# A change to a kernel

A Trainium2 kernel in Tile for eight cores. Each change is traced through the code before it is run; then its result is given, and at the end why.

## The inputs

From the reference program:

~~~python
kernel_name = 'mk_recurrent_d1_jaxref_r2_12dc44'
~~~

The reference program's inputs, by name, type and shape, before any split over the cores:

~~~text
L0_attn_x: bfloat16 [4, 1024, 1024]
L0_attn_qkv_w: bfloat16 [3072, 1024]
L0_attn_qkv_norm_w: bfloat16 [1024]
L0_attn_proj_w: bfloat16 [1024, 1024]
L0_attn_proj_norm_w: bfloat16 [1024]
L0_attn_norm_w: bfloat16 [1024]
L0_attn_s: bfloat16 [16]
L0_ffn_weight: bfloat16 [1024, 1024]
L0_ffn_bias: bfloat16 [1024]
~~~

## The kernel

This version passes the check below. Parts that the changes do not touch are left out, as marked.

~~~python
import concourse.bass as bass
from concourse import mybir
from concourse.libnrt import (
    PhysicalAddress,
    get_dma_mask_from_physical,
    logical_to_physical_core_id,
)
from concourse.kernels.custom_comms.operand import DstId, remote_transfer
from concourse.masks import make_identity
F32 = mybir.dt.float32
BF = mybir.dt.bfloat16
U16 = mybir.dt.uint16
# ... lines 13 to 16 left out
EPS32 = 1.1920928955078125e-07
NSTEP = 8
def input_shard_spec():
    hg = ("core_b", "hbm")
    return {
        "L0_attn_x": ("core_a", None, None),
        "L0_attn_proj_w": (hg, None),
        "L0_attn_norm_w": (hg,),
        "L0_attn_proj_norm_w": (hg,),
        "L0_attn_s": (hg,),
        "L0_ffn_weight": (hg, None),
        "L0_ffn_bias": (hg,),
# ... lines 29 to 36 left out
def _split(me, dsts, total):
    per, taken, out = total // len(dsts), 0, []
    for d in dsts:
        free = get_dma_mask_from_physical(me, d) & ~taken
        mine = [e for e in range(16) if free >> e & 1][:per]
        assert len(mine) == per
        m = sum(1 << e for e in mine)
        taken |= m
        out.append(m)
    return out
def kernel(tc, ins, outs):
    with tc.manual_schedule():
        _body(tc, ins, outs)
def _body(tc, ins, outs):
    nc = tc.nc
    x = ins["L0_attn_x"]
    qkv_w = ins["L0_attn_qkv_w"]
    proj_w = ins["L0_attn_proj_w"]
    ffn_w = ins["L0_ffn_weight"]
    out = outs[0]
    V, S, G, T = nc.vector, nc.scalar, nc.gpsimd, nc.tensor
    pools = []
    def pool(**kw):
        p = tc.tile_pool(**kw)
        pools.append(p)
        return p.__enter__()
    const = pool(name="const", bufs=1)
    wpool = pool(name="wpool", bufs=1)
    xin = pool(name="xin", bufs=1)
    hpool = pool(name="hpool", bufs=2)
    small = pool(name="small", bufs=4)
    zpool = pool(name="zpool", bufs=2)
# ... lines 69 to 76 stand in the diff
        return const.tile(shape, dt, name=name)
    wn = [(wtmp if j < 3 else wkeep).tile([128, 2, 1024], BF, name="wn%d" % j) for j in range(5)]
    ffn_v = ffn_w[:, :].rearrange("(a p) d -> p a d", p=128)
    nc.scalar.dma_start(out=wn[3][:, 0, :], in_=ffn_v[:, 0, :])
    s_row = sb([1, 4], BF, "s_row")
    nc.scalar.dma_start(out=s_row[:], in_=ins["L0_attn_s"][:].unsqueeze(0))
    vec = sb([12, 128], BF, "vec")
    nc.scalar.dma_start(out=vec[0:8, :], in_=ins["L0_attn_qkv_norm_w"][:].rearrange("(k p) -> k p", p=128))
    nc.scalar.dma_start(out=vec[8:10, :], in_=ins["L0_attn_norm_w"][:].rearrange("(k p) -> k p", p=128))
    nc.scalar.dma_start(out=vec[10:12, :], in_=ins["L0_attn_proj_norm_w"][:].rearrange("(k p) -> k p", p=128))
    bias_bc = sb([128, 256], BF, "bias_bc")
    hg = nc.sync.partition_id() % 4
    xt = {}
    def load_x(rnd, bb):
        t = xin.tile([128, 1024], BF, name="xt%d" % bb)
        nc.sync.dma_start(out=t[:], in_=x[bb, bass.ds(hg * 128 + rnd * 512, 128), :])
        xt[rnd, bb] = t
    def load_qkv(j):
        nc.sync.dma_start(out=wn[j][:],
                          in_=qkv_w[bass.ds(hg * 256 + j * 1024, 256), :].rearrange("(a p) d -> p a d", p=128))
    load_x(0, 0)
    nc.sync.dma_start(out=wn[3][:, 1, :], in_=ffn_v[:, 1, :])
    load_qkv(0)
    load_qkv(1)
    load_x(0, 1)
    load_qkv(2)
    nc.sync.dma_start(out=bias_bc[:], in_=ins["L0_ffn_bias"][:].partition_broadcast(128))
    bg_v = nc.vector.partition_id() // 4
    bg_s = nc.scalar.partition_id() // 4
    ones = sb([128, 128], F32, "ones")
    V.memset(ones[:], 1.0)
    onesb = sb([128, 128], BF, "onesb")
    V.memset(onesb[:], 1.0)
    mhalf = sb([128, 4], F32, "mhalf")
    V.memset(mhalf[:], -0.5)
    ident = sb([128, 128], BF, "ident")
    make_identity(nc, ident[:])
    iota_t = sb([128, 128], F32, "iota_t")
    G.iota(iota_t[:], pattern=[[1, 128]], base=0, channel_multiplier=0, allow_small_or_imprecise_dtypes=True)
    diff = sb([128, 128], F32, "diff")
    G.iota(diff[:], pattern=[[1, 128]], base=0, channel_multiplier=-1, allow_small_or_imprecise_dtypes=True)
# ... lines 118 to 123 stand in the diff
    yall = [sb([128, 4, 520], BF, "yall%d" % c) for c in range(LAST)]
    yl = [sb([128, 4, 264], BF, "yl%d" % bb) for bb in range(2)]
    dpool = pool(name="dpool", bufs=1, space=bass.MemoryType.DRAM)
    obuf = [dpool.tile([4, 128, 1024], BF, name="obuf%d" % c) for c in range(LAST)]
    ol = [sb([128, 8, 256], BF, "ol%d" % bb) for bb in range(2)]
    groups = [list(range(8))]
    nsem = [3, 2 * NSTEP, NSTEP + 1, NSTEP + 1, 3 + 4 + 2 * (NSTEP + 1)]
    col = tc.collective(
        replica_groups=groups, sems=sum(nsem),
        shared_outs=[t[:] for t in mall] + [t[:] for h in hT for t in h] + [t[:] for t in yall + yl + obuf + ol])
    cc = col.__enter__()
    free_sems = list(cc.sems)
    def take(n):
        r = free_sems[:n]
        del free_sems[:n]
        return r
    sem_m = take(3)
    sem_h = [take(2) for c in range(NSTEP)]
    sem_y = take(NSTEP + 1)
    sem_o = take(NSTEP + 1)
    unsettled = {}
    def sent(key, slot, n, src):
        unsettled[key] = (slot, n, src)
    def settle(key):
        if key in unsettled:
            slot, n, src = unsettled.pop(key)
            cc.wait_inc(slot, n, acquire_for_writing=[src], block_collective=True)
    def mean_send(i, src):
        (slot,) = take(1)
        inc = cc.remote_dma_broadcast_einops(mall[i][:], src, remote_sem=sem_m[i], repeat="R p f -> S p R f", local_sem=slot)
        sent(("m", i), slot, nc.gpsimd.remote_dma_broadcast_local_sem_inc, src)
        cc.wait_inc(sem_m[i], inc, acquire=[mall[i][:]])
    def group_send(key, src, dst_of, sem_of):
        (slot,) = take(1)
        for arm in tc.SwitchCoreId([ET.Pool], n=256):
            r, phys = _peers(arm)
            me, g0 = phys[r], r - r % 4
            dsts = phys[g0:g0 + 4]
            tr = []
            for d, m in zip(dsts, _split(me, dsts, 16)):
                pa = PhysicalAddress.from_phys(d)
                tr.append(remote_transfer(dst_ids=[DstId(rid=pa.rid, pnc=pa.pnc)], dma_engine_mask=m,
                                          remote_sem=sem_of(r % 4).sem, src=src, dst=dst_of(r % 4)))
            cc.remote_dma_fused(tr, local_sem=slot)
        sent(key, slot, 16, src)
    def ln_stats(rnd, bb):
        st = small.tile([128, 2, 6], F32, name="st")
        for i in range(2):
# ... lines 172 to 183 stand in the diff
        V.tensor_scalar(out=h[:], in0=xt[rnd, bb][:], scalar1=mv[:, 0:1], scalar2=ap[:, 0:1],
                        op0=ALU.subtract, op1=ALU.mult)
        hs = hpool.tile([128, 1028], BF, name="hsend")
        ic = small.tile([128, 2], F32, name="xic")
        V.tensor_scalar(out=ic[:, 0:1], in0=ap[:, 1:2], scalar1=a[:, 0:1], scalar2=ap[:, 0:1], op0=ALU.mult, op1=ALU.mult)
        V.tensor_copy(out=hs[:, 1024:1025], in_=ic[:, 0:1])
        V.tensor_tensor(out=hs[:, 1025:1026], in0=ic[:, 0:1], in1=hs[:, 1024:1025], op=ALU.subtract)
# ... lines 191 to 197 stand in the diff
    def send_h(rnd, bb, hs):
        group_send(("h", rnd, bb), hs[:], lambda g: hT[g + 4 * rnd][bb][:], lambda g: sem_h[g + 4 * rnd][bb])
        for g in range(4):
            cc.wait_inc(sem_h[g + 4 * rnd][bb], 4, acquire=[hT[g + 4 * rnd][bb][:]])
    wq = wpool.tile([128, 8, 256], BF, name="wq")
    wkv = wpool.tile([128, 8, 512], BF, name="wkv")
    wf = wpool.tile([128, 8, 256], BF, name="wf")
    wp = wpool.tile([128, 8, 256], BF, name="wp")
    wT = [wq[:], wkv[:, :, 0:256], wkv[:, :, 256:512], wf[:], wp[:]]
    wabs = {}
    def w_and(j):
        t = wkeep.tile([128, 1024], BF, name="wabs", bufs=2)
        V.tensor_scalar(out=t[:].bitcast(U16), in0=wn[j][:, bass.ds(bg_v, 1), :].rearrange("p a d -> p (a d)").bitcast(U16),
                        scalar1=0x7FFF, scalar2=None, op0=ALU.bitwise_and)
        wabs[j] = t
    def w_sum(j, dst, first, last):
        for i in range(8):
# ... lines 215 to 221 stand in the diff
    def w_ev(j, a, ps, eng):
        dst = wT[j][:, :, a * 128:(a + 1) * 128]
        if eng is S:
            S.copy(out=dst, in_=ps[:])
        else:
            V.tensor_copy(out=dst, in_=ps[:])
    def z_act(z, w, inv):
        S.activation(out=z, in_=w, func=AF.Copy, scale=inv, bias=192.0)
    def z_dve(z, w, inv):
        V.tensor_scalar(out=z, in0=w, scalar1=inv, scalar2=192.0, op0=ALU.mult, op1=ALU.add)
    def z_low(z):
        V.tensor_scalar(out=z, in0=z, scalar1=-192.0, scalar2=-1.0, op0=ALU.add, op1=ALU.max)
    def z_high(w, z):
        V.tensor_scalar(out=w, in0=z, scalar1=1.0, scalar2=None, op0=ALU.min)
    def z_high_nw(w, z, nw):
        for k in range(8):
            V.tensor_scalar(out=w[:, k, :], in0=z[:, k, :], scalar1=1.0, scalar2=nw[:, k:k + 1], op0=ALU.min, op1=ALU.mult)
    def new_z():
        return zpool.tile([128, 8, 512], BF, name="z")
    def mean_in2(i):
        ps = psS.tile([128, 16], F32, name="sc")
        T.matmul(ps[:], lhsT=ones[0:1, :], rhs=mall[i][:].rearrange("p r f -> p (r f)"), start=True, stop=True)
        tot = sb([128, 2], F32, "tot%d" % i)
        V.tensor_reduce(out=tot[:], in_=ps[:].rearrange("p (r f) -> p f r", f=2), axis=AX.X, op=ALU.add)
        return tot
    def mean_in(i, lo):
        T.matmul(pacc[:, lo:lo + 16], lhsT=ones[0:1, :], rhs=mall[i][:].rearrange("p r f -> p (r f)"), start=True, stop=True)
# ... lines 249 to 368 stand in the diff
                T.matmul(ps[:, p, bb * 128:(bb + 1) * 128], lhsT=wT[j][:, k, p * 128:(p + 1) * 128],
                         rhs=htv(c, bb, k), start=k == 0, stop=k == 7)
    def q_ev(c, ps):
        qb = QB[c % 2]
        pv = ps[:].rearrange("q p (b t) -> q (p b) t", b=2)
        qv = qb[:].rearrange("q p b h t -> q (p b) h t")
        V.tensor_copy(out=qv[0:64, :, 0, :], in_=pv[0:64])
        S.copy(out=qv[64:128, :, 1, :], in_=pv[64:128])
        ql = work.tile([128, 2, 2, 128], BF, name="ql")
        V.tensor_tensor(out=ql[:], in0=ps[:].rearrange("q p (b t) -> q p b t", b=2),
                        in1=lamq[:].unsqueeze(2).to_broadcast([128, 2, 2, 128]), op=ALU.mult)
        st["ql", c] = ql
    def k_ev(c, ps):
        kt = work.tile([128, 2, 256], BF, name="kt")
        S.copy(out=kt[:], in_=ps[:])
        st["kt", c] = kt
    def tok_mm(c, j, ps, bb):
        for k in range(8):
            T.matmul(ps[:, bb, :], lhsT=htv(c, bb, k), rhs=wT[j][:, k, :], start=k == 0, stop=k == 7)
    def v_ev(c, ps):
        vp = VP[c % 2]
        vv = bass.AP(vp.tensor, vp[:].offset, [vp[:].ap[0], [256, 4], [192, 2], [1, 64]])
        S.copy(out=vv, in_=ps[:].rearrange("q b (p h e) -> q (b p) h e", p=2, h=2))
    def scores(c):
        last = c == NSTEP - 1
        qb, kt = QB[c % 2], st["kt", c]
        sps = []
        for bb in range(2):
            ps = psS.tile([128, 4, 128], F32, name="sc")
            for p in range(2):
                T.matmul(ps[:, 2 * p:2 * p + 2, :], lhsT=kt[:, p, bb * 128:(bb + 1) * 128],
# ... lines 400 to 406 stand in the diff
        st["pr"] = []
        for bb in range(2):
            pm = work.tile([128, 4, 128], BF, name="pm", bufs=3)
            V.tensor_tensor(out=pm[:], in0=sps[bb][:], in1=mask[:], op=ALU.mult)
            st["pr"].append(pm)
        if not last:
            kr = work.tile([128, 2, 4, 64], BF, name="kr")
            V.tensor_tensor(out=kr[:], in0=kps[:, 0:4, :].rearrange("q (b p) (h d) -> q b (p h) d", b=2, h=2),
                            in1=lamr[:].unsqueeze(1).unsqueeze(3).to_broadcast([128, 2, 4, 64]), op=ALU.mult)
            st["kr"] = kr
    def ops_mm(c, bbs=(0, 1)):
        pr, vp, ql, sbd = st["pr"], VP[c % 2], st["ql", c], SB[(c + 1) % 2]
        if 0 in bbs:
            st["ops"] = psO.tile([128, 2, 2, 128], F32, name="ops")
        ops = st["ops"]
        for bb in bbs:
            for p in range(2):
                for h in range(2):
                    T.matmul(ops[:, p, bb, :], lhsT=vp[:, bb, 2 * p + h, :], rhs=pr[bb][:, 2 * p + h, :],
                             start=h == 0, stop=(h == 1 and c == 0))
                if c > 0:
                    T.matmul(ops[:, p, bb, :], lhsT=sbd[:, bb, p, :], rhs=ql[:, p, bb, :], start=False, stop=True)
    def kv_mm(c):
        vp, kr = VP[c % 2], st["kr"]
        kvp = psO.tile([128, 2, 2, 128], F32, name="kvps")
        for bb in range(2):
            for p in range(2):
                rhs = bass.AP(vp.tensor, vp[:].offset + bb * 512 + p * 256, [vp[:].ap[0], [192, 2], [1, 64]])
                T.matmul(kvp[:, bb, p, :], lhsT=kr[:, bb, 2 * p:2 * p + 2, :].rearrange("q h d -> q (h d)"),
                         rhs=rhs, start=True, stop=True)
        st["kvp"] = kvp
    def y_scale(c):
        ops = st["ops"]
        ysend = work.tile([128, 520], BF, name="ysend", bufs=4)
        sq = work.tile([128, 2, 2, 128], BF, name="sq")
        S.activation(out=sq[:], in_=ops[:], func=AF.Square)
        for p in range(2):
            V.tensor_scalar(out=ysend[:, p * 256:(p + 1) * 256], in0=ops[:, p, :, :].rearrange("q b t -> q (b t)"),
                            scalar1=nwy[:, p:p + 1], scalar2=None, op0=ALU.mult)
        st["ysend"], st["sq"] = ysend, sq
    def y_scale_last(bb):
        ops = st["ops"]
        ysend = work.tile([128, 264], BF, name="ysl", bufs=2)
        sq = work.tile([128, 2, 128], BF, name="sql", bufs=2)
        S.activation(out=sq[:], in_=ops[:, :, bb, :], func=AF.Square)
        for p in range(2):
            V.tensor_scalar(out=ysend[:, p * 128:(p + 1) * 128], in0=ops[:, p, bb, :],
                            scalar1=nwy[:, p:p + 1], scalar2=None, op0=ALU.mult)
        return ysend, sq
    def stats_last(bb, ysend, sq):
        sps = psS.tile([128, 2], F32, name="sc")
        for p in range(2):
            T.matmul(sps[:], lhsT=sq[:, p, :], rhs=stw[:, p, :], start=p == 0, stop=p == 1)
        V.tensor_copy(out=ysend[:, 256:258], in_=sps[:])
        V.tensor_tensor(out=ysend[:, 258:260], in0=sps[:], in1=ysend[:, 256:258], op=ALU.subtract)
# ... lines 462 to 465 left out
    def kv_add(c):
        s_new, kvp = S32[c % 2], st["kvp"]
        for hh in range(2):
# ... lines 469 to 472 left out
            else:
                V.tensor_tensor(out=s_new[sl], in0=kvs, in1=st["dec"][sl], op=ALU.add)
    def kv_post(c):
        s_new, sb_new = S32[c % 2], SB[c % 2]
        for hh in range(2):
            sl = slice(64 * hh, 64 * hh + 64)
            G.tensor_copy(out=sb_new[sl, :, :, 64 * hh:64 * hh + 64], in_=s_new[sl])
        dec = small.tile([128, 2, 2, 64], F32, name="dec", bufs=2)
        G.tensor_tensor(out=dec[:], in0=s_new[:], in1=lamT[:].unsqueeze(1).unsqueeze(3).to_broadcast([128, 2, 2, 64]),
                        op=ALU.mult)
        st["dec"] = dec
    def stats_mm(c):
        sq = st["sq"]
        sps = psS.tile([128, 2, 2], F32, name="sc")
        for bb in range(2):
            for p in range(2):
                T.matmul(sps[:, bb, :], lhsT=sq[:, p, bb, :], rhs=stw[:, p, :], start=p == 0, stop=p == 1)
        spf = sps[:].rearrange("q b s -> q (b s)")
        ysend = st["ysend"]
        V.tensor_copy(out=ysend[:, 512:516], in_=spf)
        V.tensor_tensor(out=ysend[:, 516:520], in0=spf, in1=ysend[:, 512:516], op=ALU.subtract)
    def send_y(c):
        settle(("y", c - 2))
        group_send(("y", c), st["ysend"][:], lambda g: yall[c][:, g, :], lambda g: sem_y[c])
        cc.wait_inc(sem_y[c], 16, acquire=[yall[c][:]])
    gs = {}
    def ffn_ev(c, ps):
        fs = small.tile([128, 2], F32, name="fs")
        for bb in range(2):
            V.tensor_scalar(out=fs[:, bb:bb + 1], in0=hT[c][bb][:, 1024:1025], scalar1=1.0, scalar2=None, op0=ALU.mult)
            V.scalar_tensor_tensor(out=fs[:, bb:bb + 1], in0=hT[c][bb][:, 1025:1026], scalar=fs[:, bb:bb + 1],
                                   in1=meff[:, 1:2], op0=ALU.add, op1=ALU.mult)
        zf = work.tile([128, 2, 256], F32, name="zf")
        for bb in range(2):
            V.scalar_tensor_tensor(out=zf[:, bb, :], in0=ps[:, bb, :], scalar=fs[:, bb:bb + 1], in1=bias_bc[:],
                                   op0=ALU.mult, op1=ALU.add)
        g = work.tile([128, 2, 256], BF, name="g", bufs=6)
        S.activation(out=g[:], in_=zf[:], func=AF.Silu)
        gs[c] = g
    def rr_chain(c, ya, lo, nb):
        ss = small.tile([128, 2 * nb], F32, name="ss%d" % nb)
        V.tensor_reduce(out=ss[:], in_=ya[:, :, lo:lo + 4 * nb].rearrange("q g (l f) -> q f g l", l=2), axis=AX.XY, op=ALU.add)
        sv_ = ss[:].rearrange("q (b s) -> q b s", s=2)
        r1 = small.tile([128, nb], F32, name="r1%d" % nb)
        V.tensor_scalar(out=r1[:], in0=sv_[:, :, 0], scalar1=cst[:, 2:3], scalar2=1e-6 * EPS32, op0=ALU.mult, op1=ALU.add)
        r2 = small.tile([128, nb], F32, name="r2%d" % nb)
        V.scalar_tensor_tensor(out=r2[:], in0=sv_[:, :, 1], scalar=cst[:, 0:1], in1=r1[:], op0=ALU.mult, op1=ALU.add)
        G.tensor_tensor(out=r2[:], in0=r2[:], in1=mhalf[:, 0:nb], op=ALU.pow)
        rr = small.tile([128, nb], F32, name="rr%d" % nb)
        G.tensor_tensor(out=rr[:], in0=r2[:], in1=cst[:, 1:2].to_broadcast([128, nb]), op=ALU.mult)
        return rr
    def proj_mm(c, bb, ps):
        ya = yall[c]
        for j in range(8):
            o = (j % 2) * 256 + bb * 128
            T.matmul(ps[:, bb, :], lhsT=ya[:, j // 2, o:o + 128], rhs=wT[4][:, j, :], start=j == 0, stop=j == 7)
    def proj_ev(c, ps, rr):
        g = gs[c]
        tmp = work.tile([128, 2, 256], BF, name="tmp")
        for bb in range(2):
            V.scalar_tensor_tensor(out=tmp[:, bb, :], in0=ps[:, bb, :], scalar=rr[:, bb:bb + 1], in1=g[:, bb, :],
                                   op0=ALU.mult, op1=ALU.mult)
        ob = work.tile([128, 2, 256], BF, name="ob", bufs=4)
        V.tensor_tensor(out=ob[:], in0=tmp[:], in1=xs[:, :, c, :], op=ALU.add)
        return ob
    def send_o(c, ob):
        settle(("o", c - 2))
        (slot,) = take(1)
        for arm in tc.SwitchCoreId([ET.Pool, ET.SP], n=256):
# ... lines 542 to 545 left out
            cc.remote_dma_fused([remote_transfer(
                dst_ids=[DstId(rid=pa.rid, pnc=pa.pnc)], dma_engine_mask=m, remote_sem=sem_o[c].sem, src=ob[:],
# ... lines 548 to 551 left out
        sent(("o", c), slot, 8, ob[:])
    def out_last(bb):
        c = LAST
        rr = rr_chain(c, yl[bb], 256, 1)
        ps = new_mm()
        for j in range(8):
            o = (j % 2) * 128
            T.matmul(ps[:, 0, :], lhsT=yl[bb][:, j // 2, o:o + 128], rhs=wT[4][:, j, :], start=j == 0, stop=j == 7)
        tmp = work.tile([128, 256], BF, name="tmpl")
        V.scalar_tensor_tensor(out=tmp[:], in0=ps[:, 0, :], scalar=rr[:, 0:1], in1=gs[c][:, bb, :], op0=ALU.mult, op1=ALU.mult)
        ob = work.tile([128, 256], BF, name="obl")
        V.tensor_tensor(out=ob[:], in0=tmp[:], in1=xs[:, bb, c, :], op=ALU.add)
        (slot,) = take(1)
        i = LAST + bb
        for arm in tc.SwitchCoreId([ET.Pool, ET.SP], n=256):
            r, phys = _peers(arm)
            pa = PhysicalAddress.from_phys(phys[0])
            (m,) = _split(phys[r], [phys[0]], 8)
            cc.remote_dma_fused([remote_transfer(
                dst_ids=[DstId(rid=pa.rid, pnc=pa.pnc)], dma_engine_mask=m, remote_sem=sem_o[i].sem, src=ob[:],
                dst=ol[bb][:, r, :])], local_sem=slot)
            if r == 0:
                cc.wait_inc(sem_o[i], 64, acquire=[ol[bb][:]])
                for bg in range(2):
                    nc.sync.dma_start(
                        out=out[2 * bg + bb, c * 128:(c + 1) * 128, :].rearrange("p (h f) -> p h f", h=4),
                        in_=ol[bb][:, 4 * bg:4 * bg + 4, :])
        sent(("o", i), slot, 8, ob[:])
    def proj_sum():
        p0 = w_tr(4, 0)
# ... lines 582 to 592 stand in the diff
        V.tensor_scalar(out=meff[:, 2:3], in0=tot[:, 0:1], scalar1=1.0 / (1024 * 1024), scalar2=1e-5, op0=ALU.mult, op1=ALU.max)
        V.reciprocal(out=minv[:, 2:3], in_=meff[:, 2:3])
        zp = new_z()
        z_act(zp[:, :, 0:256], wp[:], minv[:, 2:3])
        z_low(zp[:, :, 0:256])
        z_high(wp[:], zp[:, :, 0:256])
        m3 = sb([128, 1], F32, "m3")
        V.tensor_scalar(out=m3[:], in0=meff[:, 0:1], scalar1=meff[:, 0:1], scalar2=meff[:, 0:1], op0=ALU.mult, op1=ALU.mult)
# ... lines 601 to 661 stand in the diff
        else:
            psf[c] = new_mm()
            tok_mm(c, 3, psf[c], 0)
            tok_mm(c, 3, psf[c], 1)
            ffn_ev(c, psf[c])
            rr = rr_chain(c - 1, yall[c - 1], 512, 2)
        if last:
            ops_mm(c, (0,))
            y0 = y_scale_last(0)
            ops_mm(c, (1,))
            y1 = y_scale_last(1)
            ob = proj_ev(c - 1, psp, rr)
            psf[c] = new_mm()
            tok_mm(c, 3, psf[c], 0)
            stats_last(0, *y0)
            stats_last(1, *y1)
            send_o(c - 1, ob)
            tok_mm(c, 3, psf[c], 1)
            ffn_ev(c, psf[c])
            out_last(0)
            out_last(1)
# ... lines 683 to 688 stand in the diff
            psq = new_mm()
            qk_mm(c + 1, 0, psq, 0)
        stats_mm(c)
# ... lines 692 to 705 stand in the diff
            settle(("h", 0, 0))
# ... lines 707 to 718 stand in the diff
    for p in reversed(pools):
        p.__exit__(None, None, None)
~~~

## The check

Each version is built for the chip and then run in the instruction-level simulator with its race detector on. The run must end, and the outputs must be finite and agree with the reference within bounds. A version can fail by a data race, a semaphore race, a deadlock, NaN or inf, wrong values, a read of memory that it has not written, or a refusal by the build. The simulator fills memory that was never written with NaN and refuses most reads of bytes that still belong to an earlier tile. Tile gives a tile its slot at its first write; tiles of one tag take their slots in the order in which the code first writes them, while other ready work may be reordered; a deadlock over slots is found when the kernel is built.

## Change 1, to the kernel above

~~~diff
--- before.py
+++ after.py
@@ -69,8 +69,7 @@
     wkeep = pool(name="wkeep", bufs=1)
     wtmp_cm = tc.tile_pool(name="wtmp", bufs=1)
     wtmp = wtmp_cm.__enter__()
-    psT = pool(name="psT", bufs=2, space=bass.MemoryType.PSUM)
-    psM = pool(name="psM", bufs=2, space=bass.MemoryType.PSUM)
+    psM = pool(name="psM", bufs=4, space=bass.MemoryType.PSUM)
     psS = pool(name="psS", bufs=2, space=bass.MemoryType.PSUM)
     psO = pool(name="psO", bufs=1, space=bass.MemoryType.PSUM)
     def sb(shape, dt=F32, name=None):
@@ -118,6 +117,18 @@
     rev = sb([128, 1], F32, "rev")
     G.iota(rev[:], pattern=[[1, 1]], base=128, channel_multiplier=-1, allow_small_or_imprecise_dtypes=True)
     V.tensor_scalar(out=diff[:], in0=diff[:], scalar1=0.0, scalar2=None, op0=ALU.max)
+    QB, VP, SB = [], [], []
+    for i in range(2):
+        t = sb([128, 2, 2, 2, 128], BF, "QB%d" % i)
+        G.memset(t[:], 0.0)
+        QB.append(t)
+        t = sb([128, 2, 4, 128], BF, "VP%d" % i)
+        G.memset(t[:], 0.0)
+        VP.append(t)
+        t = sb([128, 2, 2, 128], BF, "SB%d" % i)
+        G.memset(t[:], 0.0)
+        SB.append(t)
+    S32 = [sb([128, 2, 2, 64], F32, "S32_%d" % i) for i in range(2)]
     mall = [sb([1, 8, 2], F32, "mall%d" % i) for i in range(3)]
     hT = [[wpool.tile([128, 1028], BF, name="hT%d_%d" % (c, bb)) for bb in range(2)] for c in range(NSTEP)]
     LAST = NSTEP - 1
@@ -172,12 +183,25 @@
             V.bn_stats(out=st[:, i, :], in_=xt[rnd, bb][:, i * 512:(i + 1) * 512])
         mv = small.tile([128, 2], F32, name="mv")
         V.bn_aggr(out=mv[:], in_=st[:])
+        return (mv, *ln_tail(mv[:, 1:2], 1.0))
+    def ln_tail(var, scale):
         a = small.tile([128, 2], F32, name="xa")
-        V.tensor_scalar(out=a[:, 0:1], in0=mv[:, 1:2], scalar1=1.0 + EPS32, scalar2=EPS32 * 1e-5, op0=ALU.mult, op1=ALU.add)
-        V.tensor_scalar(out=a[:, 1:2], in0=mv[:, 1:2], scalar1=1e-5, scalar2=None, op0=ALU.add)
+        V.tensor_scalar(out=a[:, 0:1], in0=var, scalar1=(1.0 + EPS32) * scale, scalar2=EPS32 * 1e-5, op0=ALU.mult, op1=ALU.add)
+        V.tensor_scalar(out=a[:, 1:2], in0=var, scalar1=scale, scalar2=1e-5, op0=ALU.mult, op1=ALU.add)
         ap = small.tile([128, 2], F32, name="xap")
         G.tensor_tensor(out=ap[:], in0=a[:], in1=mhalf[:, 0:2], op=ALU.pow)
-        return mv, a, ap
+        return a, ap
+    def ln_sum_act(rnd, bb):
+        xv = xt[rnd, bb]
+        mv = small.tile([128, 2], F32, name="mv")
+        sums = small.tile([128, 2], F32, name="xsum")
+        junk = zpool.tile([128, 8, 512], BF, name="z")
+        jv = junk[:, 0:2, :].rearrange("p k f -> p (k f)")
+        S.activation(out=jv, in_=xv[:], func=AF.Copy, accum_out=sums[:, 0:1])
+        V.tensor_scalar(out=mv[:, 0:1], in0=sums[:, 0:1], scalar1=1.0 / 1024, scalar2=None, op0=ALU.mult)
+        V.tensor_scalar(out=mv[:, 1:2], in0=sums[:, 0:1], scalar1=-1.0 / 1024, scalar2=None, op0=ALU.mult)
+        S.activation(out=jv, in_=xv[:], func=AF.Square, bias=mv[:, 1:2], accum_out=sums[:, 1:2])
+        return mv, sums
     def ln_apply(rnd, bb, stats):
         mv, a, ap = stats
         h = hpool.tile([128, 1024], BF, name="h")
@@ -191,7 +215,7 @@
         V.memset(hs[:, 1026:1028], 0.0)
         return h, hs
     def h_transpose(h):
-        ps = psT.tile([128, 8, 128], BF, name="psT")
+        ps = psM.tile([128, 8, 128], BF, name="psT", tag="mm")
         for k in range(8):
             T.transpose(ps[:, k, :], h[:, k * 128:(k + 1) * 128], ident[:])
         return ps
@@ -215,7 +239,7 @@
             T.matmul(dst, lhsT=wabs[j][:, i * 128:(i + 1) * 128], rhs=onesb[:, 0:1],
                      start=first and i == 0, stop=last and i == 7)
     def w_tr(j, a):
-        ps = psT.tile([128, 8, 128], BF, name="psT")
+        ps = psM.tile([128, 8, 128], BF, name="psT", tag="mm")
         for k in range(8):
             T.transpose(ps[:, k, :], wn[j][:, a, k * 128:(k + 1) * 128], ident[:])
         return ps
@@ -249,120 +273,11 @@
         tot = sb([128, 2], F32, "tot%d" % i)
         V.tensor_reduce(out=tot[:], in_=pacc[:, lo:lo + 16].rearrange("p (r f) -> p f r", f=2), axis=AX.X, op=ALU.add)
         return tot
-    cps = psO.tile([128, 2, 2, 128], F32, name="ops")
-    T.matmul(cps[:, 0, 0, 0:4], lhsT=onesb[0:1, :], rhs=s_row[:], start=True, stop=True)
-    s_neg = sb([128, 4], F32, "s_neg")
-    V.tensor_scalar(out=s_neg[:], in0=cps[:, 0, 0, 0:4], scalar1=-1.0, scalar2=None, op0=ALU.mult)
-    sc_neg = sb([128, 2], F32, "sc_neg")
-    sv = s_neg[:].rearrange("p (a b) -> p a b", b=2)
-    V.tensor_copy(out=sc_neg[0:64, :], in_=sv[0:64, :, 0])
-    V.tensor_copy(out=sc_neg[64:128, :], in_=sv[64:128, :, 1])
-    lamq = sb([128, 2, 128], BF, "lamq")
-    lamT = sb([128, 2], F32, "lamT")
-    mask = sb([128, 4, 128], F32, "mask")
-    lamr = sb([128, 4], F32, "lamr")
-    for h in range(4):
-        S.activation(out=mask[:, h, :], in_=diff[:], func=AF.Exp, scale=s_neg[:, h:h + 1])
-    for p in range(2):
-        S.activation(out=lamq[:, p, :], in_=iota_t[:], func=AF.Exp, scale=sc_neg[:, p:p + 1])
-    S.activation(out=lamT[:], in_=sc_neg[:], func=AF.Exp, scale=128.0)
-    S.activation(out=lamr[:], in_=s_neg[:], func=AF.Exp, scale=rev[:, 0:1])
-    pacc = psO.tile([128, 512], F32, name="kvps")
-    meff = sb([128, 3], F32, "meff")
-    minv = sb([128, 3], F32, "minv")
-    msend = [sb([1, 2], F32, "msend%d" % i) for i in range(3)]
-    part = sb([128, 4], F32, "part")
-    for t in msend:
-        V.memset(t[:], 0.0)
-    f0 = w_tr(3, 0)
-    w_ev(3, 0, f0, V)
-    st00 = ln_stats(0, 0)
-    f1 = w_tr(3, 1)
-    w_ev(3, 1, f1, S)
-    w_and(3)
-    w_sum(3, pacc[:, 1:2], True, True)
-    h00, hs00 = ln_apply(0, 0, st00)
-    V.tensor_copy(out=part[:, 1:2], in_=pacc[:, 1:2])
-    hp = h_transpose(h00)
-    T.matmul(cps[0:1, 0, 1, 1:2], lhsT=part[:, 1:2], rhs=ones[:, 0:1], start=True, stop=True)
-    V.tensor_copy(out=msend[1][:, 0:1], in_=cps[0:1, 0, 1, 1:2])
-    mean_send(1, msend[1][:])
-    V.tensor_copy(out=hs00[:, 0:1024], in_=hp[:].rearrange("p k t -> p (k t)"))
-    send_h(0, 0, hs00)
-    wsumQ = sb([128, 1], F32, "wsumQ")
-    wjunk = zpool.tile([128, 8, 512], BF, name="z")
-    S.activation(out=wjunk[:, 0:2, :].rearrange("p k f -> p (k f)"),
-                 in_=wn[0][:, bass.ds(bg_s, 1), :].rearrange("p a d -> p (a d)"), func=AF.Abs, accum_out=wsumQ[:])
-    q0 = w_tr(0, 0)
-    w_ev(0, 0, q0, S)
-    w_and(1)
-    w_sum(1, pacc[:, 0:1], True, True)
-    V.tensor_copy(out=part[:, 0:1], in_=pacc[:, 0:1])
-    vps = psS.tile([128, 12], BF, name="sc")
-    T.transpose(vps[:], vec[:], ident[0:12, 0:12])
-    vcol = sb([128, 12], F32, "vcol")
-    V.tensor_copy(out=vcol[:], in_=vps[:])
-    nwq32, nwo32 = vcol[:, 0:8], vcol[:, 8:10]
-    st01 = ln_stats(0, 1)
-    totF = mean_in(1, 32)
-    V.tensor_scalar(out=meff[:, 1:2], in0=totF[:, 0:1], scalar1=1.0 / (1024 * 1024), scalar2=None, op0=ALU.mult)
-    V.tensor_scalar(out=minv[:, 1:2], in0=meff[:, 1:2], scalar1=1e-10, scalar2=None, op0=ALU.add)
-    V.reciprocal(out=minv[:, 1:2], in_=minv[:, 1:2])
-    z = new_z()
-    zf_ = z[:, :, 0:256]
-    z_dve(zf_, wf[:], minv[:, 1:2])
-    z_low(zf_)
-    z_high(wf[:], zf_)
-    w_and(2)
-    w_sum(2, pacc[:, 3:4], True, True)
-    h01, hs01 = ln_apply(0, 1, st01)
-    hp = h_transpose(h01)
-    V.tensor_copy(out=part[:, 3:4], in_=pacc[:, 3:4])
-    T.matmul(cps[0:1, 0, 1, 0:1], lhsT=part[:, 0:1], rhs=ones[:, 0:1], start=True, stop=False)
-    T.matmul(cps[0:1, 0, 1, 0:1], lhsT=wsumQ[:], rhs=ones[:, 0:1], start=False, stop=False)
-    T.matmul(cps[0:1, 0, 1, 0:1], lhsT=part[:, 3:4], rhs=ones[:, 0:1], start=False, stop=True)
-    V.tensor_copy(out=msend[0][:, 0:1], in_=cps[0:1, 0, 1, 0:1])
-    mean_send(0, msend[0][:])
-    V.tensor_copy(out=hs01[:, 0:1024], in_=hp[:].rearrange("p k t -> p (k t)"))
-    send_h(0, 1, hs01)
-    q1 = w_tr(0, 1)
-    w_ev(0, 1, q1, S)
-    for j in (1, 2):
-        for a in range(2):
-            ps = w_tr(j, a)
-            w_ev(j, a, ps, S)
-    load_x(1, 1)
-    nc.sync.dma_start(out=wn[4][:], in_=proj_w[:, :].rearrange("(a p) d -> p a d", p=128))
-    load_x(1, 0)
-    xs = wpool.tile([128, 2, NSTEP, 256], BF, name="xs")
-    for bb in range(2):
-        nc.sync.dma_start(out=xs[:, bb, :, :],
-                          in_=x[bb].rearrange("(c p) d -> p c d", p=128)[:, :, bass.ds(hg * 256, 256)])
-    G.affine_select(out=mask[:], in_=mask[:], pattern=[[0, 4], [1, 128]], compare_op=ALU.is_ge,
-                    fill=0.0, base=0, channel_multiplier=-1)
-    QB, VP, SB = [], [], []
-    for i in range(2):
-        t = sb([128, 2, 2, 2, 128], BF, "QB%d" % i)
-        G.memset(t[:], 0.0)
-        QB.append(t)
-        t = sb([128, 2, 4, 128], BF, "VP%d" % i)
-        G.memset(t[:], 0.0)
-        VP.append(t)
-        t = sb([128, 2, 2, 128], BF, "SB%d" % i)
-        G.memset(t[:], 0.0)
-        SB.append(t)
-    S32 = [sb([128, 2, 2, 64], F32, "S32_%d" % i) for i in range(2)]
-    stw = sb([128, 2, 2], BF, "stw")
-    G.memset(stw[:], 1.0)
-    G.tensor_tensor(out=stw[:, :, 1], in0=nwo32, in1=nwo32, op=ALU.mult)
-    nwy = sb([128, 2], F32, "nwy")
-    G.tensor_tensor(out=nwy[:], in0=nwo32, in1=vcol[:, 10:12], op=ALU.mult)
-    cst = sb([128, 4], F32, "cst")
     st = {}
     def htv(c, bb, k):
         return hT[c][bb][:, k * 128:(k + 1) * 128]
     def new_mm():
-        return psM.tile([128, 2, 256], F32, name="mm")
+        return psM.tile([128, 2, 256], F32, name="mm", tag="mm")
     def qk_mm(c, j, ps, bb):
         for p in range(2):
             for k in range(8):
@@ -400,7 +315,7 @@
                          rhs=qb[:, p, bb, :, :], start=True, stop=True)
             sps.append(ps)
         if not last:
-            kps = psT.tile([128, 8, 128], BF, name="psT")
+            kps = psM.tile([128, 8, 128], BF, name="psT", tag="mm")
             for bb in range(2):
                 for p in range(2):
                     T.transpose(kps[:, bb * 2 + p, :], kt[:, p, bb * 128:(bb + 1) * 128], ident[:])
@@ -582,11 +497,11 @@
         p1 = w_tr(4, 1)
         w_ev(4, 0, p0, S)
         w_ev(4, 1, p1, S)
-        w_and(4)
-        w_sum(4, pacc[:, 2:3], True, True)
-        V.tensor_copy(out=part[:, 2:3], in_=pacc[:, 2:3])
-        T.matmul(cps[0:1, 0, 1, 2:3], lhsT=part[:, 2:3], rhs=ones[:, 0:1], start=True, stop=True)
-        V.tensor_copy(out=msend[2][:, 0:1], in_=cps[0:1, 0, 1, 2:3])
+        ps = psS.tile([128, 16], F32, name="sc")
+        w_sum(4, ps[:, 0:1], True, True)
+        V.tensor_copy(out=part[:, 2:3], in_=ps[:, 0:1])
+        T.matmul(ps[0:1, 8:9], lhsT=part[:, 2:3], rhs=ones[:, 0:1], start=True, stop=True)
+        V.tensor_copy(out=msend[2][:, 0:1], in_=ps[0:1, 8:9])
         mean_send(2, msend[2][:])
     def proj_quant():
         tot = mean_in2(2)
@@ -601,61 +516,169 @@
         V.tensor_scalar(out=cst[:, 0:1], in0=m3[:], scalar1=m3[:, 0:1], scalar2=1.0 / (64 * 1024), op0=ALU.mult, op1=ALU.mult)
         V.tensor_scalar(out=cst[:, 1:2], in0=m3[:], scalar1=meff[:, 2:3], scalar2=0.125, op0=ALU.mult, op1=ALU.mult)
         V.tensor_scalar(out=cst[:, 2:3], in0=cst[:, 0:1], scalar1=EPS32, scalar2=None, op0=ALU.mult)
-    early = 4
+    cps = psO.tile([128, 2, 2, 128], F32, name="ops")
+    T.matmul(cps[:, 0, 0, 0:4], lhsT=onesb[0:1, :], rhs=s_row[:], start=True, stop=True)
+    s_neg = sb([128, 4], F32, "s_neg")
+    V.tensor_scalar(out=s_neg[:], in0=cps[:, 0, 0, 0:4], scalar1=-1.0, scalar2=None, op0=ALU.mult)
+    sc_neg = sb([128, 2], F32, "sc_neg")
+    sv = s_neg[:].rearrange("p (a b) -> p a b", b=2)
+    V.tensor_copy(out=sc_neg[0:64, :], in_=sv[0:64, :, 0])
+    V.tensor_copy(out=sc_neg[64:128, :], in_=sv[64:128, :, 1])
+    lamq = sb([128, 2, 128], BF, "lamq")
+    lamT = sb([128, 2], F32, "lamT")
+    mask = sb([128, 4, 128], F32, "mask")
+    lamr = sb([128, 4], F32, "lamr")
+    for h in range(4):
+        S.activation(out=mask[:, h, :], in_=diff[:], func=AF.Exp, scale=s_neg[:, h:h + 1])
+    for p in range(2):
+        S.activation(out=lamq[:, p, :], in_=iota_t[:], func=AF.Exp, scale=sc_neg[:, p:p + 1])
+    S.activation(out=lamT[:], in_=sc_neg[:], func=AF.Exp, scale=128.0)
+    S.activation(out=lamr[:], in_=s_neg[:], func=AF.Exp, scale=rev[:, 0:1])
+    pacc = psO.tile([128, 512], F32, name="kvps")
+    meff = sb([128, 3], F32, "meff")
+    minv = sb([128, 3], F32, "minv")
+    msend = [sb([1, 2], F32, "msend%d" % i) for i in range(3)]
+    part = sb([128, 4], F32, "part")
+    for t in msend:
+        V.memset(t[:], 0.0)
+    vps = psS.tile([128, 12], BF, name="sc")
+    T.transpose(vps[:], vec[:], ident[0:12, 0:12])
+    vcol = sb([128, 12], F32, "vcol")
+    nwq32, nwo32 = vcol[:, 0:8], vcol[:, 8:10]
+    f0 = w_tr(3, 0)
+    w_ev(3, 0, f0, V)
+    st00 = ln_stats(0, 0)
+    f1 = w_tr(3, 1)
+    w_ev(3, 1, f1, S)
+    w_and(3)
+    V.tensor_copy(out=vcol[:], in_=vps[:])
+    w_sum(3, pacc[:, 1:2], True, True)
+    h00, hs00 = ln_apply(0, 0, st00)
+    V.tensor_copy(out=part[:, 1:2], in_=pacc[:, 1:2])
+    hp = h_transpose(h00)
+    T.matmul(cps[0:1, 0, 1, 1:2], lhsT=part[:, 1:2], rhs=ones[:, 0:1], start=True, stop=True)
+    V.tensor_copy(out=msend[1][:, 0:1], in_=cps[0:1, 0, 1, 1:2])
+    mean_send(1, msend[1][:])
+    V.tensor_copy(out=hs00[:, 0:1024], in_=hp[:].rearrange("p k t -> p (k t)"))
+    send_h(0, 0, hs00)
+    G.affine_select(out=mask[:], in_=mask[:], pattern=[[0, 4], [1, 128]], compare_op=ALU.is_ge,
+                    fill=0.0, base=0, channel_multiplier=-1)
+    wsumQ = sb([128, 1], F32, "wsumQ")
+    wjunk = zpool.tile([128, 8, 512], BF, name="z")
+    S.activation(out=wjunk[:, 0:2, :].rearrange("p k f -> p (k f)"),
+                 in_=wn[0][:, bass.ds(bg_s, 1), :].rearrange("p a d -> p (a d)"), func=AF.Abs, accum_out=wsumQ[:])
+    q0 = w_tr(0, 0)
+    w_and(1)
+    w_sum(1, pacc[:, 0:1], True, True)
+    mv1, sum1 = ln_sum_act(0, 1)
+    V.tensor_copy(out=part[:, 0:1], in_=pacc[:, 0:1])
+    q1 = w_tr(0, 1)
+    w_ev(0, 0, q0, S)
+    w_and(2)
+    w_sum(2, pacc[:, 3:4], True, True)
+    totF = mean_in(1, 32)
+    V.tensor_scalar(out=meff[:, 1:2], in0=totF[:, 0:1], scalar1=1.0 / (1024 * 1024), scalar2=None, op0=ALU.mult)
+    V.tensor_scalar(out=minv[:, 1:2], in0=meff[:, 1:2], scalar1=1e-10, scalar2=None, op0=ALU.add)
+    V.reciprocal(out=minv[:, 1:2], in_=minv[:, 1:2])
+    V.tensor_copy(out=part[:, 3:4], in_=pacc[:, 3:4])
+    T.matmul(cps[0:1, 0, 1, 0:1], lhsT=part[:, 0:1], rhs=ones[:, 0:1], start=True, stop=False)
+    T.matmul(cps[0:1, 0, 1, 0:1], lhsT=wsumQ[:], rhs=ones[:, 0:1], start=False, stop=False)
+    T.matmul(cps[0:1, 0, 1, 0:1], lhsT=part[:, 3:4], rhs=ones[:, 0:1], start=False, stop=True)
+    z = new_z()
+    zf_ = z[:, :, 0:256]
+    z_dve(zf_, wf[:], minv[:, 1:2])
+    V.tensor_copy(out=msend[0][:, 0:1], in_=cps[0:1, 0, 1, 0:1])
+    a1, ap1 = ln_tail(sum1[:, 1:2], 1.0 / 1024)
+    mean_send(0, msend[0][:])
+    z_low(zf_)
+    z_high(wf[:], zf_)
+    w_ev(0, 1, q1, S)
+    h01, hs01 = ln_apply(0, 1, (mv1, a1, ap1))
+    k0 = w_tr(1, 0)
+    w_ev(1, 0, k0, S)
     psf = {}
-    for c in range(early):
-        psf[c] = new_mm() if c < 2 else psS.tile([128, 2, 256], F32, name="sc")
-        tok_mm(c, 3, psf[c], 0)
-    for c in range(early):
-        tok_mm(c, 3, psf[c], 1)
+    psf[0] = new_mm()
+    tok_mm(0, 3, psf[0], 0)
+    hp = h_transpose(h01)
+    S.copy(out=hs01[:, 0:1024], in_=hp[:].rearrange("p k t -> p (k t)"))
+    send_h(0, 1, hs01)
+    psf[1] = new_mm()
+    tok_mm(1, 3, psf[1], 0)
     totA = mean_in(0, 16)
     V.tensor_scalar(out=meff[:, 0:1], in0=totA[:, 0:1], scalar1=1.0 / (3072 * 1024), scalar2=1e-5, op0=ALU.mult, op1=ALU.max)
     V.reciprocal(out=minv[:, 0:1], in_=meff[:, 0:1])
+    k1 = w_tr(1, 1)
+    w_ev(1, 1, k1, S)
     z = new_z()
     z_dve(z[:, :, 0:256], wq[:], minv[:, 0:1])
+    v0 = w_tr(2, 0)
+    for c in (2, 3):
+        psf[c] = psS.tile([128, 2, 256], F32, name="sc")
+    tok_mm(2, 3, psf[2], 0)
+    w_ev(2, 0, v0, S)
+    v1 = w_tr(2, 1)
+    tok_mm(3, 3, psf[3], 0)
+    w_ev(2, 1, v1, S)
+    z_low(z[:, :, 0:256])
+    z_high_nw(wq[:], z[:, :, 0:256], nwq32)
     zkv = new_z()
     z_act(zkv[:, :, 0:256], wT[1], minv[:, 0:1])
     z_act(zkv[:, :, 256:512], wT[2], minv[:, 0:1])
-    z_low(z[:, :, 0:256])
-    z_high_nw(wq[:], z[:, :, 0:256], nwq32)
+    stw = sb([128, 2, 2], BF, "stw")
+    G.memset(stw[:], 1.0)
+    G.tensor_tensor(out=stw[:, :, 1], in0=nwo32, in1=nwo32, op=ALU.mult)
+    nwy = sb([128, 2], F32, "nwy")
+    G.tensor_tensor(out=nwy[:], in0=nwo32, in1=vcol[:, 10:12], op=ALU.mult)
+    cst = sb([128, 4], F32, "cst")
+    gate = sb([1, 2], BF, "gate")
+    nc.sync.dma_start(out=gate[:], in_=hs01[0:1, 0:2])
+    load_x(1, 1)
+    nc.sync.dma_start(out=wn[4][:], in_=proj_w[:, :].rearrange("(a p) d -> p a d", p=128))
+    load_x(1, 0)
+    xs = wpool.tile([128, 2, NSTEP, 256], BF, name="xs")
+    for bb in range(2):
+        nc.sync.dma_start(out=xs[:, bb, :, :],
+                          in_=x[bb].rearrange("(c p) d -> p c d", p=128)[:, :, bass.ds(hg * 256, 256)])
+    early = 4
+    for c in range(early):
+        tok_mm(c, 3, psf[c], 1)
     wtmp_cm.__exit__(None, None, None)
     work = pool(name="work", bufs=2, reuse_waits="tile")
     ffn_ev(0, psf[0])
     z_low(zkv[:])
     z_high_nw(wkv[:], zkv[:], nwq32)
+    psq = new_mm()
+    qk_mm(0, 0, psq, 0)
+    qk_mm(0, 0, psq, 1)
+    q_ev(0, psq)
     ffn_ev(1, psf[1])
-    ps = new_mm()
-    qk_mm(0, 0, ps, 0)
-    qk_mm(0, 0, ps, 1)
+    stx = {}
     for c in range(NSTEP):
         last = c == LAST
-        if c == 0:
-            q_ev(0, ps)
-        ps = new_mm()
-        qk_mm(c, 1, ps, 0)
-        qk_mm(c, 1, ps, 1)
-        k_ev(c, ps)
-        ps = new_mm()
-        tok_mm(c, 2, ps, 0)
-        tok_mm(c, 2, ps, 1)
-        v_ev(c, ps)
+        psk = new_mm()
+        qk_mm(c, 1, psk, 0)
+        qk_mm(c, 1, psk, 1)
+        k_ev(c, psk)
+        psv = new_mm()
+        tok_mm(c, 2, psv, 0)
+        tok_mm(c, 2, psv, 1)
+        v_ev(c, psv)
         if c == 0:
             ffn_ev(2, psf[2])
             ffn_ev(3, psf[3])
+            w_and(4)
+        if c in (1, 2):
+            hx = ln_apply(1, 2 - c, stx.pop(2 - c))
         scores(c)
-        if c == 0:
-            proj_sum()
         if c == 0:
             psq = new_mm()
             qk_mm(1, 0, psq, 0)
             qk_mm(1, 0, psq, 1)
-        elif last:
+        elif c < early or last:
             rr = rr_chain(c - 1, yall[c - 1], 512, 2)
-            psp = new_mm()
-            proj_mm(c - 1, 0, psp)
-            proj_mm(c - 1, 1, psp)
-        elif c < early:
-            rr = rr_chain(c - 1, yall[c - 1], 512, 2)
+            if c in (1, 2):
+                hp = h_transpose(hx[0])
+                S.copy(out=hx[1][:, 0:1024], in_=hp[:].rearrange("p k t -> p (k t)"))
             psp = new_mm()
             proj_mm(c - 1, 0, psp)
             proj_mm(c - 1, 1, psp)
@@ -683,6 +706,11 @@
             break
         ops_mm(c)
         kv_mm(c)
+        if c == 0:
+            q_ev(1, psq)
+            proj_sum()
+        elif c < early:
+            ob = proj_ev(c - 1, psp, rr)
         y_scale(c)
         kv_add(c)
         if c > 0:
@@ -692,14 +720,14 @@
         send_y(c)
         if c > 0:
             qk_mm(c + 1, 0, psq, 1)
+            q_ev(c + 1, psq)
         if c >= early:
             psp = new_mm()
             proj_mm(c - 1, 0, psp)
             proj_mm(c - 1, 1, psp)
         kv_post(c)
-        if c > 0:
+        if c >= early:
             ob = proj_ev(c - 1, psp, rr)
-        q_ev(c + 1, psq)
         if c > 0:
             send_o(c - 1, ob)
         if c == 0:
@@ -707,12 +735,9 @@
             settle(("h", 0, 1))
             proj_quant()
         if c in (1, 2):
-            h, hs = ln_apply(1, 2 - c, stx)
-            hp = h_transpose(h)
-            S.copy(out=hs[:, 0:1024], in_=hp[:].rearrange("p k t -> p (k t)"))
-            send_h(1, 2 - c, hs)
+            send_h(1, 2 - c, hx[1])
         if c in (0, 1):
-            stx = ln_stats(1, 1 - c)
+            stx[1 - c] = ln_stats(1, 1 - c)
     for key in list(unsettled):
         settle(key)
     col.__exit__(None, None, None)
~~~

### Trace

1. Hunks in the diff's order:
- Pools: `psT` (2) and `psM` (2) become `psM` with `bufs=4`.
- QB/VP/SB memsets and `S32` move to the start.
- `ln_stats` is split into `ln_tail`. `ln_sum_act` adds `xsum` and one more `z` tile.
- `h_transpose`, `w_tr`, `kps` and `new_mm` share tag `mm`.
- `proj_sum` uses an `sc` bank in place of `pacc`/`cps`, and `w_and(4)` leaves it.
- The prologue is reordered; a `gate` DMA is added.
- Loop: `ln_apply`, `h_transpose`, `q_ev`, `proj_ev` and `proj_sum` move, and `stx` becomes a dict.

2. PSUM size. `[128, 8, 128]` BF is 2048 bytes and `[128, 2, 256]` F32 is 2048 bytes, so one bank each. mm 4, sc 2, ops 1 and kvps 1 make 8 banks, as 2+2+2+2 did.

3. Can tag `mm` run out of slots in the prologue? First writes in code order: f0, f1, hp(h00), q0, q1, k0, psf0, hp(h01), psf1, k1, v0, v1, psq.
- f0 and f1 are copied by `w_ev` before hp is written. hp is copied to `hs00` before q0.
- q0 stays live across q1, then `w_ev(0, 0, q0, S)` frees it. q1 is copied before k0, and k0 before psf0.
- psf0, hp, psf1: hp is copied by `S.copy(out=hs01...` before psf1. With k1 three are live.
- k1 is copied by `w_ev(1, 1, k1, S)` before v0. At v0, psf0 and psf1 are live and two slots are free.
- v0 is copied before v1, and v1 before psq. `ffn_ev(0, psf[0])` also precedes psq.
At most three of four are live.

4. Would the choice of slot matter? A strict ring would give v0 the slot of psf0, whose last reader follows `tok_mm(c, 3, psf[c], 1)`, which is behind v0 on the tensor queue. That would be a cycle. Slots are taken from a free pool after the releases of finished tiles, not by a fixed turn, so v0 takes the slot of hp or k1. This closes on the allocator, and remains the least comfortable point.

5. Tag `mm` in the loop.
- c=0: psk is copied by `k_ev`, psv by `v_ev`, kps is read by `kr` inside `scores`. psq stays until `q_ev(1, psq)`, then p0 and p1 are taken. psf1 was freed before the loop.
- c=1: kps, then hp (copied by S at once), psp, and psq. psp is read by `proj_ev` after `kv_mm`, before psq is taken.
- c=4: psf, psq, then psp; psq is read by `q_ev(c + 1, psq)` before psp.
- c=7: kps is not taken; psp is read before psf[7].
Four slots always suffice.

6. Tag `sc` (2). vps comes first and `V.tensor_copy(out=vcol[:], in_=vps[:])` ends it. psf[2] and psf[3] then hold both banks. `mean_in(0, 16)` uses `pacc`, not `sc`. `ffn_ev(2...)` and `ffn_ev(3...)` stand before `scores(0)`, so both banks are back. At c=0 `proj_sum` follows the two `pm` reads and `ops_mm`, so its `sc` tile can start, and it ends at `msend[2]` before `stats_mm`.

7. Does the new `proj_sum` bank lose a sum? `w_sum(4, ps[:, 0:1], True, True)` finishes eight matmuls, V copies column 0 to `part`, and only then does the matmul with `lhsT=part[:, 2:3]` start at column 8. Its `start=True` clears bits, not data (the Trainium skill's PSUM page), and column 0 has already been read. `ps[0:1, 8:9]` is written before V reads it.

8. psO tags. cps' last use is now `msend[0]`; `pacc`'s last is `totA`. Both come before `ops_mm(0)` and `kv_mm(0)` take ops and kvps. In cps the three matmuls with start True, False, False stand adjacent on the tensor queue. In pacc, columns 1, 0, 3, 32 and 16 are each a closed group, and the V copies come after their own group.

9. `ln_sum_act`. S writes `jv` and `sums[:, 0:1]`; V makes mean and minus mean; S does Square with `bias=mv[:, 1:2]`, giving the sum of (x − mean)². `ln_tail(sum1[:, 1:2], 1.0 / 1024)` gives a[0] = var·(1+EPS32) + EPS32·1e-5 and a[1] = var + 1e-5, the old values. A per-partition bias pointer and an accumulator output are legal on ScalarE. `wsumQ` already used an accumulator that nothing initialised. `ln_apply` reads `mv[:, 0:1]`, which is written.

10. `z` slots (2): wjunk, junk, z(wf), z(wq), zkv, zp. z(wf) needs wjunk finished, z(wq) needs junk, zkv needs z(wf), whose `z_high` precedes. Every release is earlier in code.

11. Inputs to quantization. `wq` needs `w_ev(0, 0)` and `w_ev(0, 1)`, both before `z_dve(z[:, :, 0:256], wq[:]...`. `zkv` needs k0, k1, v0, v1 copied: all before the two `z_act`. `nwq32` is a view taken before `vcol` is written, but its first read, `z_high_nw`, is far behind the copy. `wT` is likewise built from unwritten tiles.

12. Does the cross-core order still make progress? Sends go m1, h00, m0, h01, as before. Before h01 leaves, a core waits for m1 (`mean_in(1, 32)`) and for the h00 piece in hT[0][0] (`tok_mm(0, 3, psf[0], 0)`). Every core sends those before waiting. `mean_in(0, 16)` stands after m0. No cycle.

13. Gate DMA: `out=gate[:], in_=hs01[0:1, 0:2]`, both BF, 2 elements. `S.copy` writes those bytes, and the remote send only reads them, so two readers overlap. `gate` has no reader. The wn[4], xt and xs loads follow it in the sync queue. None of the work before it reads those loads.

14. `hsend` has two slots. `ln_apply(1, 1)` at c=1 writes hs00's slot; `settle(("h", 0, 0))` ran at the end of c=0. At c=2 hs01's slot is settled too, and the gate read is tracked by Tile. `stx[1]` is set at c=0 and popped at c=1; `stx[0]` at c=1, popped at c=2. `xt[1, 1]` overwrites xt1 after `ln_apply(0, 1)`, its last reader.

15. Moved readers. `proj_ev(c - 1)` for c=1..3 uses `rr`, `psp`, `gs[c-1]` and `xs`, all produced earlier. `ob` uses only slots 0 to 2 there. `cst` is filled by `proj_quant` at the end of c=0, before `rr_chain(0)`. `q_ev(c + 1)` writes the QB read by `scores(c-1)`, and ql has two slots. `w_and(4)` reads wn[4] from `wkeep`; the third and fourth `wabs` reuse slots whose `w_sum` precedes. hT[4] is sent at c=1 and c=2, before the q product at c=3.

16. Space: the diff adds `gate` and four small `xsum` buffers, a few hundred bytes at most; the total cannot be formed from the printed lines. Lines 462 to 465 and 542 to 551 are left out and do not decide anything here.

17. No fault stands. The riskiest new access is v0's transpose into a shared `mm` bank while psf[0] and psf[1] are held. `w_ev(1, 1, k1, S)` and `S.copy(out=hs01[:, 0:1024]...` close it by freeing two slots beforehand. A slot deadlock is the leading residual risk. The forecast is a pass.

Verdict before the run: it passes the check (chance of passing: 77 in 100).

### Result

The version passed the check.

## Why change 1 passed

A near version deadlocked:

~~~text
concourse.bass_interp.DeadlockException: Deadlock detected!
Tile ops_1283 (needed by I-1284, InstMatmult from kernel.py::340) is waiting for a slot of tag 'ops' (without tag= or offset=, a tile's tag is its name) of pool 'psO' (bufs=1); all of that tag's slots are held by ops_235.
If the tiles on a line above must be live at the same time, raise bufs= for their tag or give some of them another tag.
Core 0, ins I-1285, InstMatmult from kernel.py::340 deadlocked waiting for instruction I-1284, InstMatmult from kernel.py::340 to start in instruction I-1285
[cut]
~~~

From that version to this one:

~~~diff
--- before.py
+++ after.py
@@ -498,9 +498,9 @@
         w_ev(4, 0, p0, S)
         w_ev(4, 1, p1, S)
-        w_and(4)
-        w_sum(4, pacc[:, 2:3], True, True)
-        V.tensor_copy(out=part[:, 2:3], in_=pacc[:, 2:3])
-        T.matmul(cps[0:1, 0, 1, 2:3], lhsT=part[:, 2:3], rhs=ones[:, 0:1], start=True, stop=True)
-        V.tensor_copy(out=msend[2][:, 0:1], in_=cps[0:1, 0, 1, 2:3])
+        ps = psS.tile([128, 16], F32, name="sc")
+        w_sum(4, ps[:, 0:1], True, True)
+        V.tensor_copy(out=part[:, 2:3], in_=ps[:, 0:1])
+        T.matmul(ps[0:1, 8:9], lhsT=part[:, 2:3], rhs=ones[:, 0:1], start=True, stop=True)
+        V.tensor_copy(out=msend[2][:, 0:1], in_=ps[0:1, 8:9])
         mean_send(2, msend[2][:])
     def proj_quant():
~~~

The place most easily broken was the one-slot `psO` pool. The change moves the `proj_sum()` call from just after `scores(0)` to after `ops_mm(0)` and `kv_mm(0)`.

In the near version `proj_sum` still wrote and read `cps`, a tile named `ops`, so that tile could not be released before those accesses. The new `ops` tile from `psO.tile([128, 2, 2, 128], F32, name="ops")` needs the only slot. Its first matmul stands before `proj_sum`'s matmul in the tensor engine's order, so each waits on the other. The message says this: `ops_1283` waits, and "all of that tag's slots are held by ops_235". The message does not name the variable, but `ops_235` must be `cps`: the only other tiles named `ops` are those of `ops_mm`, and the first of these cannot start while `proj_sum` has yet to use `cps`. `pacc`, named `kvps`, would have been held across `kv_mm(0)` in the same way; the message does not report that (not run separately).

Here `ps = psS.tile([128, 16], F32, name="sc")` takes over both uses. The last access to `cps` becomes the copy into `msend[0]`, and the last to `pacc` becomes `totA`, both before the loop. The earlier passing kernel used `cps` too, but called `proj_sum()` before `ops_mm(0)`.

The rule comes from the message and the code: a slot frees only after its tile's last access.

On a chip. No chip run of this version is shown, and a pass in the simulator leaves that open.

The trace in hindsight. The forecast was right. Step 8 decided it: it places the last uses of `cps` and `pacc` before `ops_mm(0)` and `kv_mm(0)`. Step 6 closes the replacement: `proj_sum`'s `sc` bank comes after the two `pm` reads and is finished before `stats_mm`.

Step 17 ranks the `mm` bank of `v0` as the riskiest access, while the near version broke on tag `ops`. Step 16's list of left-out lines is inexact, since lines 546 and 547 are printed and lines 469 to 472 of `kv_add` are also left out.

Step 16 rests on unseen code where it says the left-out lines "do not decide anything here". Step 4 rests on free-pool slot choice: a strict turn over four slots would give `v0` the slot of `psf[0]` and lock, and the clean build settles that doubt. The pass also settles the space total that step 16 could not form.

To carry over. When a call is moved past the first write of a new tile in a one-slot tag, check whether the moved code still touches the earlier tile of that tag; here both `cps` and `pacc` had to leave `proj_sum`.
